# A change to a kernel

A Trainium2 kernel in raw Bass. Each change is traced through the code before it is run; then its result is given, and at the end why.

## The inputs

From the reference program:

~~~python
kernel_name = 'mk_conv_preact_d2_conv_nchw256_38b39b'
~~~

The reference program's inputs, by name, type and shape:

~~~text
x: float32 [8, 256, 64, 64]
L0_conv_w_qkv: float32 [768, 256]
L0_conv_w_kg: float32 [36, 192]
L0_conv_b_kg: float32 [36]
L0_conv_alpha: float32 []
L0_conv_beta: float32 []
L0_conv_w_proj: float32 [256, 256]
L1_conv_w_off: float32 [27, 256, 3, 3]
L1_conv_b_off: float32 [27]
L1_conv_w: float32 [256, 256, 3, 3]
~~~

## The kernel

This version passes the check below. Parts that the changes do not touch are left out, as marked.

~~~python
from contextlib import ExitStack
import concourse.bass as bass
from concourse import mybir
# ... lines 4 to 9 stand in the diff
P = 128
C = 256
H = W = 64
L = H * W
CH = 512
NCH = L // CH
RO = 8
EW = W + 2
# ... lines 18 to 24 stand in the diff
        self.sem, self.n, self.prog = sem, 0, []
    def do(self, fn, *waits, sig=True):
        if sig:
            self.n += 1
        self.prog.append((waits, fn, (self.sem, 1) if sig else None))
        return (self.sem, self.n) if sig else None
    def dma(self, fn, slot, *waits):
        slot.n += 16
        self.prog.append((waits, fn, (slot.sem, 16)))
        return (slot.sem, slot.n)
    def run(self, eng):
        seen = {}
        for waits, fn, signal in self.prog:
# ... lines 38 to 41 left out
            for name, (value, sem) in need.items():
                if seen.get(name, 0) < value:
                    seen[name] = value
                    eng.wait_ge(sem, value)
# ... lines 46 to 48 left out
class Slot:
    def __init__(self, sem):
        self.sem, self.n = sem, 0
class Ring:
    def __init__(self, items):
        self.items, self.i = items, 0
        self.free = [()] * len(items)
    def take(self):
        k = self.i % len(self.items)
# ... lines 58 to 64 stand in the diff
        def sb(name, shape, dt=F32):
            return ctx.enter_context(nc.sbuf_tensor(name, shape, dt))
# ... lines 67 to 80 stand in the diff
        s_al = sb("s_al", [P, 2])
# ... lines 82 to 92 stand in the diff
        IDX = [sb(f"IDX{i}", [P, 32 * 9], U32) for i in range(2)]
        WT = [sb(f"WT{i}", [P, 32 * 9, 4]) for i in range(2)]
        st1 = sb("st1", [P, 2, 8, 6])
        st2 = sb("st2", [P, 2, 8, 6])
        mv = sb("mv", [P, 2, 2])
# ... lines 98 to 133 stand in the diff
        def load(k, dst, src):
            return sp.dma(lambda e: e.dma_start(dst, src), d_w[k])
        w_qkv = load(0, s_wqkv[:, :, :], wqkv.rearrange("(h p) o -> p h o", p=P))
        w_kg = load(1, s_wkg[:, :, :], wkg.rearrange("m p o -> p m o"))
        w_proj = load(2, s_wproj[:, :, :], wproj.rearrange("(h p) o -> p h o", p=P))
        w_off = load(3, s_woff[:, :, :, :], woff.rearrange("(h p) t o -> p h t o", p=P))
        w_conv = load(4, s_wconv[:, :, :, :], wconv.rearrange("(h p) t o -> p h t o", p=P))
# ... lines 141 to 147 stand in the diff
        w_r1 = load(12, row[0:1, 36:63], boff)
        w_r2 = load(13, row[0:1, 63:64], alpha)
        w_r3 = load(14, row[0:1, 64:65], beta)
        b_ab = pool.do(lambda e: e.partition_broadcast(s_ab[:, :], row[0:1, 0:36]), w_r0)
        b_bo = pool.do(lambda e: e.partition_broadcast(s_bo[:, :], row[0:1, 36:63]), w_r1)
# ... lines 153 to 159 stand in the diff
            s_base[:, :, :], s_base[:, :, :], s_bo[:, 0:18].unsqueeze(1).broadcast_to([P, 4, 18]), ALU.add), w_base, b_bo)
        zeroed = []
        for i in range(2):
            for n, (dst, src) in enumerate([(T[i][0:EW, 0:C], G[0][0:EW, 0:C]),
                                            (T[i][(EH - 1) * EW:EH * EW, C:2 * C], G[0][0:EW, 0:C])]):
                zeroed.append(sp.dma(lambda e, dst=dst, src=src: e.dma_start(dst, src), d_zero[2 * i + n], m_z))
        x_in = {}
        x_free = [()] * NX
        gn1_ready, gn2_ready = {}, {}
        x1_done = {}
        table_ready, idx_ready = {}, {}
        gather_done = {}
# ... lines 172 to 178 stand in the diff
        cv_free = [()]
        v_free = [()] * NV
        unit_of = {"g": 0}
# ... lines 182 to 187 stand in the diff
        def load_x(b, c):
            k, t = xv(b, c)
            x_in[b, c] = sp.dma(lambda e: e.dma_start(
                t[:, :, :], x[b, :, :].rearrange("(h p) n -> p h n", p=P)[:, :, c * CH:(c + 1) * CH]),
                d_x[k], *x_free[k])
        def norm_finish(stats, last, dst, dst_free):
            m = [dve.do(lambda e, h=h: e.bn_aggr(mv[:, h, :], stats[:, h, :, :].rearrange("p a b -> p (a b)")), *last)
                 for h in range(2)]
            k, bank, free = MMP.take()
# ... lines 197 to 200 left out
            b = dve.do(lambda e: e.tensor_tensor(gnt[:, 2, :], gnt[:, 1, :], mv[:, :, 1], ALU.add), b)
            p2 = pe.do(lambda e: e.matmul(bank[:, 2:4], s_g8[:, :], gnt[:, 2, :], start=True, stop=True), b)
            b = dve.do(lambda e: e.tensor_scalar(gnt[:, 3, :], bank[:, 2:4], 1e-5, None, ALU.add), p2)
            MMP.free[k] = (b,)
# ... lines 205 to 279 stand in the diff
            own, top, bottom = kv_row[b, c, "own"], kv_row[b, c, "top"], kv_row[b, c, "bottom"]
# ... lines 281 to 347 stand in the diff
            su = dve.do(lambda e: e.reciprocal(sm[:, 2, :], sm[:, 1, :]), su)
            su = dve.do(lambda e: e.tensor_scalar(sm[:, 1, :], sm[:, 2, :], s_al[:, 1:2], None, ALU.mult), su)
# ... lines 350 to 397 stand in the diff
                for h in range(2):
# ... lines 399 to 425 stand in the diff
            g = gn2[b % 2]
            par = b % 2
            fill = []
# ... lines 429 to 432 left out
            for h in range(2):
# ... lines 434 to 438 left out
                if c < NCH - 1:
                    norm(h, slice(RO + 1, RO + 2), v[2][:, 0:1, :])
            for r, edge in ((0, c == 0), (RO + 1, c == NCH - 1)):
# ... lines 442 to 471 stand in the diff
                        om = pe.do(lambda e, jj=jj, h=h, g3=g3: e.matmul(
                            ob[32 * g3:32 * g3 + 32, :].rearrange("p (r w) -> p r w", w=W), s_woff[:, h, 3 * g3 + jj, :],
# ... lines 474 to 496 stand in the diff
            f = dve.do(lambda e: e.tensor_copy(pf[:, :, :], pi[:, :, :]), f)
            z = dve.do(lambda e: e.reciprocal(pm[:, :, :], pq[:, :, :]), z)
            f = dve.do(lambda e: e.tensor_tensor(pg[:, :, :], pf[:, :, :], pp[:, :, :], ALU.is_gt), f)
# ... lines 500 to 502 left out
            lv = pg[:, :, :].rearrange("p t (k s) -> p t k s", s=2)
# ... lines 504 to 522 left out
        def deform(b):
            units = [(c, t) for c in range(NCH) for t in range(9)]
            flat = [(c, t, i) for c, t in units for i in range(4)]
            got = {}
            par = b % 2
            at["n"] = 0
            def issue(upto):
                while at["n"] < min(upto, len(flat)):
                    c, t, i = flat[at["n"]]
                    s = unit_of["g"] % NG
                    unit_of["g"] += 1
                    col = (4 * c + i) * 9 + t
                    got[c, t, i] = (s, pool.dma(lambda e, s=s, col=col: e.indirect_dma_start(
                        G[s][:, :], None, T[par], bass.IndirectOffsetOnAxis(ap=IDX[par][:, col:col + 1], axis=0)),
                        d_g[s], *g_free[s], *table_ready[b], *idx_ready[b, c], *zeroed))
                    at["n"] += 1
            def contract(c, t, vts):
                for oh in range(2):
                    for h in range(2):
                        k, ev = vts[h]
                        cv = pe.do(lambda e, oh=oh, h=h, k=k: e.matmul(
                            CV[oh][:, :], s_wconv[:, h, t, oh * P:(oh + 1) * P], VT[k][:, :],
                            start=(t == 0 and h == 0), stop=(t == 8 and h == 1)),
                            ev, *cv_free[0], w_conv, sig=(oh == 1))
                        if oh == 1:
                            vt_free[k] = (cv,)
                if t == 8:
                    kx, xt = xv(b, c)
                    adds = [dve.do(lambda e, oh=oh: e.tensor_tensor(xt[:, oh, :], CV[oh][:, :], xt[:, oh, :], ALU.add), cv)
                            for oh in range(2)]
                    cv_free[0] = tuple(adds)
                    st = sp.dma(lambda e: e.dma_start(
# ... lines 555 to 605 stand in the diff
            yield from layer0(b)
            yield from offset_phase(b)
        steps = sum(1 for _ in front(0))
        for b in range(NB):
# ... lines 610 to 616 stand in the diff
            for _ in fr:
                pass
        for d in d_o:
            if d.n:
                sp.prog.append(((((d.sem), d.n),), lambda e: e.nop(), None))
        block = ctx.enter_context(nc.Block())
        @block.tensor
        def _(eng):
            pe.run(eng)
        @block.vector
        def _(eng):
            dve.run(eng)
        @block.scalar
        def _(eng):
            act.run(eng)
        @block.gpsimd
        def _(eng):
            pool.run(eng)
        @block.sync
        def _(eng):
            sp.run(eng)
def layouts(np, inputs):
    f = {k: np.asarray(v) for k, v in inputs.items()}
    nb = f["x"].shape[0]
# ... lines 641 to 651 stand in the diff
    a["beta"] = f["L0_conv_beta"].reshape(1, 1)
    a["wproj"] = np.ascontiguousarray(f["L0_conv_w_proj"].T)
    woff = np.zeros((C, 9, 32), f["L1_conv_w_off"].dtype)
# ... lines 655 to 658 left out
    p = np.arange(P)
    a["ident"] = np.eye(P, dtype=np.float32)
    a["g8"] = np.kron(np.eye(16), np.full((8, 8), 0.125)).astype(np.float32)
# ... lines 662 to 673 stand in the diff
    a["selo"] = so
    t, k = np.arange(4), np.arange(9)
    base = np.zeros((P, 4, 9, 2), np.float32)
    base[..., 0] = 2 * t[None, :, None] + (p // 64)[:, None, None] + (k // 3)[None, None, :] - 1
    base[..., 1] = (p % 64)[:, None, None] + (k % 3)[None, None, :] - 1
# ... lines 679 to 693 left out
~~~

## The check

Each version is built for the chip and then run in the instruction-level simulator with its race detector on. The run must end, and the outputs must be finite and agree with the reference within bounds. A version can fail by a data race, a semaphore race, a deadlock, NaN or inf, wrong values, a read of memory that it has not written, or a refusal by the build. The simulator fills memory that was never written with NaN and refuses most reads of bytes that still belong to an earlier tile. The race detector takes semaphore waits and drains, with what follows from them, as order. Queue order serves between TensorE's matmuls and transposes, except in the row-tile case below; on another engine it does not order a compute instruction's write after an earlier compute instruction's read, whatever the distance. It also counts as data races, when nothing orders them, two engines on one PSUM bank and 32-partition quadrant, reads included; two matmuls from different row tiles of one tiling mode into one bank and quadrant; and two Pool instructions in which different Q7 cores both read or both write the same 16 partitions, the cores being counted from each operand's start partition. A wait on an engine's compute instruction covers its earlier compute instructions. Most reads of SBUF or PSUM bytes last written under another tensor's name are refused, padding included.

## Change 1, to the kernel above

~~~diff
--- before.py
+++ after.py
@@ -4,6 +4,7 @@
 F32 = mybir.dt.float32
 U32 = mybir.dt.uint32
 I32 = mybir.dt.int32
+BF16 = mybir.dt.bfloat16
 ALU = mybir.AluOpType
 ACT = mybir.ActivationFunctionType
 AX = mybir.AxisListType
@@ -18,7 +19,7 @@
 EH = H + 1
 NE = EW * EH
 NX = 12
-NG = 6
+NG = 7
 NV = 4
 class Queue:
     def __init__(self, sem):
@@ -58,7 +59,7 @@
         self.i += 1
         return k, self.items[k], self.free[k]
 def build(nc, x, wqkv, wkg, bkg, alpha, beta, wproj, woff, boff, wconv,
-          ident, g8, z64, bsel, selo, base, out):
+          ident, g8, z64, bsel, sell, selk, selo, base, out):
     NB = x.shape[0]
     ctx = ExitStack()
     with ctx:
@@ -67,14 +68,17 @@
         def sem(name):
             return ctx.enter_context(nc.semaphore(name))
         s_wqkv = sb("s_wqkv", [P, 2, 768])
-        s_wkg = sb("s_wkg", [P, 6, 96])
+        s_wkg = sb("s_wkg", [P, 6, 32])
         s_wproj = sb("s_wproj", [P, 2, C])
         s_woff = sb("s_woff", [P, 2, 9, 32])
         s_wconv = sb("s_wconv", [P, 2, 9, C])
         s_ident = sb("s_ident", [P, P])
         s_g8 = sb("s_g8", [P, P])
         s_z64 = sb("s_z64", [P, 64])
-        s_bsel = sb("s_bsel", [96, 6, P])
+        s_bsel = sb("s_bsel", [108, 18, P], BF16)
+        s_idb = sb("s_idb", [P, P], BF16)
+        s_sell = sb("s_sell", [96, 36])
+        s_selk = sb("s_selk", [P, 36])
         s_selo = sb("s_selo", [96, 27])
         s_base = sb("s_base", [P, 4, 18])
         s_ab = sb("s_ab", [P, 36])
@@ -82,11 +86,11 @@
         s_bo = sb("s_bo", [P, 27])
         row = sb("row", [1, 72])
         X = [sb(f"X{i}", [P, 2, CH]) for i in range(NX)]
-        XN = [sb(f"XN{i}", [P, 2, CH]) for i in range(2)]
+        XN = sb("XN", [P, 2, CH])
         KV = [sb(f"KV{i}", [P, 2, 2, RO + 2, EW]) for i in range(3)]
         QB = [sb(f"QB{i}", [P, 2, CH]) for i in range(2)]
         PD = sb("PD", [P, 2, RO + 2, EW])
-        Cpos = sb("Cpos", [P, 4, 96])
+        CB = sb("CB", [P, 4, 108], BF16)
         G = [sb(f"G{i}", [P, 1024]) for i in range(NG)]
         V = [sb(f"V{i}", [P, C]) for i in range(NV)]
         VT = [sb(f"VT{i}", [P, CH]) for i in range(4)]
@@ -98,36 +102,33 @@
         gnt = sb("gnt", [P, 4, 2])
         gn1 = [sb(f"gn1_{i}", [P, 2, 2]) for i in range(2)]
         gn2 = [sb(f"gn2_{i}", [P, 2, 2]) for i in range(2)]
-        E = [sb(f"E{i}", [P, CH]) for i in range(3)]
-        PR = [sb(f"PR{i}", [P, CH]) for i in range(2)]
+        ER = Ring([sb(f"E{i}", [P, CH]) for i in range(6)])
         ACX = sb("ACX", [P, 6 * C])
         AC = ACX[:, 0:2 * CH].rearrange("p (h n) -> p h n", h=2)
-        LS = sb("LS", [96, CH])
-        KS = sb("KS", [96, CH])
-        CT = LS
+        LS = sb("LS", [P, CH])
+        CT = LS[0:108, 0:CH // 2].bitcast(BF16)
         sm = sb("sm", [P, 3, 16])
         SC = sb("SC", [P, 432])
         sd, se, sk = SC[:, 0:144], SC[:, 144:288], SC[:, 288:432]
         TT = ACX[0:88, :].rearrange("p (a c) -> p a c", c=C)
-        OM = LS
+        OM = LS[0:96, :]
         pp, pf, pg = [SC[:, i:i + 72].rearrange("p (t k) -> p t k", t=4) for i in (0, 72, 144)]
         pi = SC[:, 216:288].bitcast(I32).rearrange("p (t k) -> p t k", t=4)
         pm, pq, pix, pm0 = [SC[:, i:i + 36].rearrange("p (t k) -> p t k", t=4) for i in (288, 324, 360, 396)]
         ps = [ctx.enter_context(nc.psum_tensor(f"ps{i}", [P, CH], F32)) for i in range(8)]
         CV = ps[0:2]
         VTP = Ring(ps[2:4])
-        BCP = Ring(ps[4:6])
-        MMP = Ring(ps[6:8])
+        MMP = Ring(ps[4:8])
         T = [nc.dram_tensor(f"table{i}", [NE, 512], F32, kind="Internal").ap() for i in range(2)]
         pe = Queue(sem("pe"))
         dve = Queue(sem("dve"))
         act = Queue(sem("act"))
         pool = Queue(sem("pool"))
         sp = Queue(sem("sp"))
-        d_w = [Slot(sem(f"d_w{i}")) for i in range(15)]
+        d_w = [Slot(sem(f"d_w{i}")) for i in range(17)]
         d_zero = [Slot(sem(f"d_zero{i}")) for i in range(4)]
         d_x = [Slot(sem(f"d_x{i}")) for i in range(NX)]
-        d_xs = [Slot(sem(f"d_xs{i}")) for i in range(2)]
+        d_xs = [Slot(sem(f"d_xs{i}")) for i in range(6)]
         d_g = [Slot(sem(f"d_g{i}")) for i in range(NG)]
         d_t = [Slot(sem(f"d_t{i}")) for i in range(2)]
         d_o = [Slot(sem(f"d_o{i}")) for i in range(NX)]
@@ -141,7 +142,9 @@
         w_id = load(5, s_ident[:, :], ident)
         w_g8 = load(6, s_g8[:, :], g8)
         w_z64 = load(7, s_z64[:, :], z64)
-        w_bsel = load(8, s_bsel[:, :, :], bsel)
+        w_bsel = load(8, s_bsel[:, :, :], bsel.bitcast(BF16))
+        w_sell = load(15, s_sell[:, :], sell)
+        w_selk = load(16, s_selk[:, :], selk)
         w_selo = load(9, s_selo[:, :], selo)
         w_base = load(10, s_base[:, :, :], base)
         w_r0 = load(11, row[0:1, 0:36], bkg)
@@ -153,7 +156,7 @@
         b_al = pool.do(lambda e: e.partition_broadcast(s_al[:, :], row[0:1, 63:65]), w_r2, w_r3)
         m_pd = dve.do(lambda e: e.memset(PD[:, :, :, :], 0.0))
         m_kv = [dve.do(lambda e, i=i: e.memset(KV[i][:, :, :, :, :], 0.0)) for i in range(3)]
-        m_cp = dve.do(lambda e: e.memset(Cpos[:, :, :], 0.0))
+        c_idb = dve.do(lambda e: e.tensor_copy(s_idb[:, :], s_ident[:, :]), w_id)
         m_z = dve.do(lambda e: e.memset(G[0][:, 0:512], 0.0))
         c_ab = dve.do(lambda e: e.tensor_scalar(s_ab[:, :], s_ab[:, :], s_al[:, 0:1], None, ALU.mult), b_ab, b_al)
         c_base = dve.do(lambda e: e.tensor_tensor(
@@ -172,7 +175,7 @@
         q_free = [(), ()]
         kv_free = [(), (), ()]
         kv_row = {}
-        xn_free = [(), ()]
+        xn_free = [()]
         pd_free = [()]
         g_free = [()] * NG
         vt_free = [()] * 4
@@ -182,6 +185,7 @@
         at = {"n": 0, "stored": 0}
         phase_free = {"a": (), "o": ()}
         lerp_done = {}
+        turned, summed = {}, {}
         def xv(b, c):
             k = (b * NCH + c) % NX
             return k, X[k]
@@ -205,75 +209,75 @@
             s = act.do(lambda e: e.activation(gnt[:, 1, :], gnt[:, 3, :], ACT.Sqrt), b)
             return dve.do(lambda e: e.reciprocal(dst[:, 1, :], gnt[:, 1, :]), s)
         def stats1(b):
-            last = []
-            for c in range(NCH):
-                k = c % 2
-                r = sp.dma(lambda e, k=k, c=c: e.dma_start(
-                    XN[k][:, :, :], x[b, :, :].rearrange("(h p) n -> p h n", p=P)[:, :, c * CH:(c + 1) * CH]),
-                    d_xs[k], *xn_free[k])
-                last = [dve.do(lambda e, k=k, c=c, h=h: e.bn_stats(st1[:, h, c, :], XN[k][:, h, :]), r) for h in range(2)]
-                xn_free[k] = tuple(last)
-                yield
+            loads = {}
+            def fetch(n):
+                c, h = divmod(n, 2)
+                i, et, free = ER.take()
+                loads[n] = (i, et, sp.dma(lambda e: e.dma_start(
+                    et[:, :], x[b, h * P:(h + 1) * P, c * CH:(c + 1) * CH]), d_xs[i], *free))
+            for n in range(4):
+                fetch(n)
+            for n in range(2 * NCH):
+                c, h = divmod(n, 2)
+                i, et, r = loads[n]
+                last = [dve.do(lambda e, et=et, c=c, h=h: e.bn_stats(st1[:, h, c, :], et[:, :]), r)]
+                ER.free[i] = tuple(last)
+                if n + 4 < 2 * NCH:
+                    fetch(n + 4)
+                if h:
+                    yield
             gn1_ready[b] = norm_finish(st1, last, gn1[b % 2], ())
             yield
         def qkv(b, c):
             gi = b * NCH + c
             k, xt = xv(b, c)
             g = gn1[b % 2]
-            n = c % 2
             nr = [dve.do(lambda e, h=h: e.tensor_scalar(
-                XN[n][:, h, :], xt[:, h, :], g[:, 0, h:h + 1], g[:, 1, h:h + 1], ALU.subtract, ALU.mult),
-                x_in[b, c], gn1_ready[b], *xn_free[n]) for h in range(2)]
+                XN[:, h, :], xt[:, h, :], g[:, 0, h:h + 1], g[:, 1, h:h + 1], ALU.subtract, ALU.mult),
+                x_in[b, c], gn1_ready[b], *xn_free[0]) for h in range(2)]
             yield
             slot = KV[gi % 3]
             qs = QB[gi % 2]
             ev = []
             done = None
+            def edge(s, r):
+                return KV[s % 3][:, :, :, r, 1:W + 1].rearrange("p a h w -> p (a h) w")
             if c == 0:
-                kv_row[b, 0, "top"] = [dve.do(lambda e: e.memset(
-                    slot[:, :, :, 0, :].rearrange("p a h w -> p (a h) w"), 0.0), *kv_free[gi % 3], m_kv[gi % 3])]
-            if c == NCH - 1:
-                kv_row[b, c, "bottom"] = [dve.do(lambda e: e.memset(
-                    slot[:, :, :, RO + 1, :].rearrange("p a h w -> p (a h) w"), 0.0), *kv_free[gi % 3], m_kv[gi % 3])]
-            up, down = [], []
+                top = pool.do(lambda e: e.memset(edge(gi, 0), 0.0), *kv_free[gi % 3], m_kv[gi % 3])
+            else:
+                top = pool.do(lambda e: e.tensor_copy(edge(gi, 0), edge(gi - 1, RO)),
+                              *kv_row[b, c - 1, "own"], *kv_free[gi % 3], m_kv[gi % 3])
+            kv_row[b, c, "top"] = [top]
+            def evacuate(m, j, bank, done):
+                if m < 2:
+                    a = act.do(lambda e: e.activation(qs[:, m, :], bank[:, :], ACT.Copy), done, *q_free[gi % 2])
+                else:
+                    kv, h = m // 2 - 1, m % 2
+                    view = bank[:, :].rearrange("p (r w) -> p r w", w=W)
+                    a = act.do(lambda e: e.activation(slot[:, kv, h, 1:RO + 1, 1:W + 1], view, ACT.Copy),
+                               done, *kv_free[gi % 3], m_kv[gi % 3])
+                ev.append(a)
+                MMP.free[j] = (a,)
+            held = None
             for m in range(6):
                 j, bank, free = MMP.take()
                 for h in range(2):
                     done = pe.do(lambda e, m=m, h=h, bank=bank: e.matmul(
-                        bank[:, :], s_wqkv[:, h, m * P:(m + 1) * P], XN[n][:, h, :], start=(h == 0), stop=(h == 1)),
+                        bank[:, :], s_wqkv[:, h, m * P:(m + 1) * P], XN[:, h, :], start=(h == 0), stop=(h == 1)),
                         *nr, *free, w_qkv, sig=(h == 1))
-                if m < 2:
-                    a = act.do(lambda e, m=m, bank=bank: e.activation(qs[:, m, :], bank[:, :], ACT.Copy), done, *q_free[gi % 2])
-                    ev.append(a)
-                    MMP.free[j] = (a,)
-                else:
-                    kv, h = m // 2 - 1, m % 2
-                    view = bank[:, :].rearrange("p (r w) -> p r w", w=W)
-                    a = act.do(lambda e, kv=kv, h=h, view=view: e.activation(
-                        slot[:, kv, h, 1:RO + 1, 1:W + 1], view, ACT.Copy), done, *kv_free[gi % 3], m_kv[gi % 3])
-                    ev.append(a)
-                    last = [a]
-                    if c > 0:
-                        a = act.do(lambda e, kv=kv, h=h, view=view: e.activation(
-                            KV[(gi - 1) % 3][:, kv, h, RO + 1, 1:W + 1], view[:, 0, :], ACT.Copy),
-                            done, *kv_free[(gi - 1) % 3])
-                        up.append(a)
-                        last.append(a)
-                    if c < NCH - 1:
-                        a = act.do(lambda e, kv=kv, h=h, view=view: e.activation(
-                            KV[(gi + 1) % 3][:, kv, h, 0, 1:W + 1], view[:, RO - 1, :], ACT.Copy),
-                            done, *kv_free[(gi + 1) % 3], m_kv[(gi + 1) % 3])
-                        down.append(a)
-                        last.append(a)
-                    MMP.free[j] = tuple(last)
+                if held is not None:
+                    evacuate(*held)
+                held = (m, j, bank, done)
                 yield
-            xn_free[n] = (done,)
+            xn_free[0] = (done,)
+            evacuate(*held)
             kv_row[b, c, "own"] = ev
             if c > 0:
-                kv_row[b, c - 1, "bottom"] = up
-            if c < NCH - 1:
-                kv_row[b, c + 1, "top"] = down
-        def attend(b, c):
+                kv_row[b, c - 1, "bottom"] = [pool.do(lambda e: e.tensor_copy(edge(gi - 1, RO + 1), edge(gi, 1)), *ev)]
+            if c == NCH - 1:
+                kv_row[b, c, "bottom"] = [pool.do(lambda e: e.memset(edge(gi, RO + 1), 0.0), *kv_free[gi % 3], m_kv[gi % 3])]
+            yield
+        def scores(b, c):
             gi = b * NCH + c
             slot = KV[gi % 3]
             qs = QB[gi % 2]
@@ -281,67 +285,80 @@
             halo = [*top, *bottom]
             ready = [*own, *halo]
             vq = qs[:, :, :].rearrange("p h (r w) -> p h r w", w=W)
-            er = Ring(E)
-            er.free = list(phase_free["e"])
-            jl, lbank, lfree = MMP.take()
             units = [(3 * g + j, g, j, h) for j in range(3) for h in range(2) for g in range(3)]
-            e_last, l_last = None, None
-            for n, (t, g, j, h) in enumerate(units):
-                i, et, free = er.take()
-                e_last = dve.do(lambda e, et=et, g=g, j=j, h=h: e.tensor_tensor(
-                    et[:, :].rearrange("p (r w) -> p r w", w=W), vq[:, h, :, :],
-                    slot[:, 0, h, g:g + RO, j:j + W], ALU.mult), *ready, *free, *phase_free["o"])
-                off = 32 - (4 * j + 2 * h)
-                l_last = pe.do(lambda e, et=et, g=g, off=off, j=j, h=h: e.matmul(
-                    lbank[32 * g:32 * g + 32, :], s_z64[:, off:off + 32], et[:, :],
-                    start=(j == 0 and h == 0), stop=(j == 2 and h == 1)), e_last, *lfree, w_z64)
-                er.free[i] = (l_last,)
-                if n % 6 == 5:
-                    yield
-            phase_free["e"] = er.free
             jk, kbank, kfree = MMP.take()
             cats = [qs[:, 0, :], qs[:, 1, :]] + [slot[:, kv, h, 1:RO + 1, 1:W + 1] for kv in range(2) for h in range(2)]
             for m in range(6):
-                o = kbank[0:96, :] if m < 2 else kbank[0:96, :].rearrange("p (r w) -> p r w", w=W)
-                k_last = pe.do(lambda e, m=m, o=o: e.matmul(o, s_wkg[:, m, :], cats[m], start=(m == 0), stop=(m == 5)),
+                o = kbank[32 * (m % 4):32 * (m % 4) + 32, :]
+                if m > 1:
+                    o = o.rearrange("p (r w) -> p r w", w=W)
+                k_last = pe.do(lambda e, m=m, o=o: e.matmul(o, s_wkg[:, m, :], cats[m], start=(m < 4), stop=(m > 1)),
                                *ready, *kfree, w_kg, sig=(m == 5))
+            jl, lbank, lfree = MMP.take()
+            def logits(group):
+                for i, et, g, j, h, ev in group:
+                    off = 32 - (4 * j + 2 * h)
+                    l_last = pe.do(lambda e, et=et, g=g, off=off, j=j, h=h: e.matmul(
+                        lbank[32 * g:32 * g + 32, :], s_z64[:, off:off + 32], et[:, :],
+                        start=(j == 0 and h == 0), stop=(j == 2 and h == 1)), group[-1][5], *lfree, w_z64)
+                    ER.free[i] = (l_last,)
+                return l_last
+            group = None
+            for n in range(6):
+                new = []
+                for t, g, j, h in units[3 * n:3 * n + 3]:
+                    i, et, free = ER.take()
+                    e_last = dve.do(lambda e, et=et, g=g, j=j, h=h: e.tensor_tensor(
+                        et[:, :].rearrange("p (r w) -> p r w", w=W), vq[:, h, :, :],
+                        slot[:, 0, h, g:g + RO, j:j + W], ALU.mult), *ready, *free, *phase_free["o"])
+                    new.append((i, et, g, j, h, e_last))
+                if group is not None:
+                    logits(group)
+                group = new
+                if n == 1:
+                    ks = act.do(lambda e: e.activation(LS[:, :], kbank[:, :], ACT.Copy), k_last,
+                                *phase_free["ls"], *phase_free["o"])
+                    MMP.free[jk] = (ks,)
+                if n == 3:
+                    ju, kt, free = MMP.take()
+                    for i in range(4):
+                        tk = pe.do(lambda e, i=i: e.matmul(
+                            kt[:, 36 * i:36 * i + 36], LS[:, P * i:P * i + P], s_selk[:, :], start=True, stop=True),
+                            ks, *free, w_selk, sig=(i == 3))
+                yield
+            l_last = logits(group)
             q_free[gi % 2] = (e_last, k_last)
-            ls = act.do(lambda e: e.activation(LS[:, :], lbank[0:96, :], ACT.Copy), l_last, *phase_free["ls"], *phase_free["o"])
+            yield
+            ls = act.do(lambda e: e.activation(LS[0:96, :], lbank[0:96, :], ACT.Copy), l_last, tk)
             MMP.free[jl] = (ls,)
-            ks = act.do(lambda e: e.activation(KS[:, :], kbank[0:96, :], ACT.Copy), k_last, *phase_free["ks"])
-            MMP.free[jk] = (ks,)
             yield
             jt, lt, free = MMP.take()
             for i in range(4):
-                tl = pe.do(lambda e, i=i: e.transpose(lt[:, 96 * i:96 * i + 96], LS[:, P * i:P * i + P], s_ident[0:96, 0:96]),
-                           ls, *free, w_id, sig=(i == 3))
-            ju, kt, free = MMP.take()
-            for i in range(4):
-                tk = pe.do(lambda e, i=i: e.transpose(kt[:, 96 * i:96 * i + 96], KS[:, P * i:P * i + P], s_ident[0:96, 0:96]),
-                           ks, *free, sig=(i == 3))
-            phase_free["ks"] = (tk,)
-            yield
-            lv = lt[:, 0:384].rearrange("p (a c) -> p a c", c=32)[:, :, 0:12]
-            kv_ = kt[:, 0:384].rearrange("p (a c) -> p a c", c=32)[:, :, 0:12]
-            lr = lt[:, 0:384].rearrange("p (t g c) -> p t g c", t=4, g=3)[:, :, :, 0:12].rearrange(
-                "p t g (j h) -> p t h g j", j=3)
+                tl = pe.do(lambda e, i=i: e.matmul(
+                    lt[:, 36 * i:36 * i + 36], LS[0:96, P * i:P * i + P], s_sell[:, :], start=True, stop=True),
+                    ls, *free, w_sell, sig=(i == 3))
+            turned[b, c] = (jt, lt, tl, ju, kt, tk)
+            yield
+        def mix(b, c):
+            gi = b * NCH + c
+            slot = KV[gi % 3]
+            units = [(3 * g + j, g, j, h) for j in range(3) for h in range(2) for g in range(3)]
+            jt, lt, tl, ju, kt, tk = turned[b, c]
             def full(ap16):
                 return ap16.rearrange("p (t h) -> p t h", t=4)
-            mx = dve.do(lambda e: e.tensor_reduce(full(sm[:, 0, :]), lr, AX.XY, ALU.max), tl)
-            subs = []
-            for t in range(4):
-                subs.append(dve.do(lambda e, t=t: e.tensor_tensor(
-                    sd[:, 36 * t:36 * t + 36].rearrange("p (g j h) -> p g j h", g=3, j=3),
-                    lt[:, 96 * t:96 * t + 96].rearrange("p (g c) -> p g c", c=32)[:, :, 0:12].rearrange("p g (j h) -> p g j h", j=3),
-                    sm[:, 0, 4 * t:4 * t + 4].unsqueeze(1).unsqueeze(1).broadcast_to([P, 3, 3, 4]), ALU.subtract), mx))
-            kk = dve.do(lambda e: e.tensor_scalar(
-                sk[:, :].rearrange("p (a c) -> p a c", c=12), kv_, s_al[:, 0:1], None, ALU.mult), tk, b_al)
-            MMP.free[jt] = (subs[-1],)
+            def by_tap(ap):
+                return ap.rearrange("p (t a h) -> p t a h", t=4, h=4)
+            mx = dve.do(lambda e: e.tensor_reduce(
+                full(sm[:, 0, :]), lt[:, 0:144].rearrange("p (t a h) -> p t h a", t=4, h=4), AX.X, ALU.max), tl, *phase_free["o"])
+            sub = dve.do(lambda e: e.tensor_tensor(
+                by_tap(sd), by_tap(lt[:, 0:144]), full(sm[:, 0, :]).unsqueeze(2).broadcast_to([P, 4, 9, 4]), ALU.subtract), mx)
+            kk = dve.do(lambda e: e.scalar_tensor_tensor(
+                sk.rearrange("p (t c) -> p t c", t=4), kt[:, 0:144].rearrange("p (t c) -> p t c", t=4), s_al[:, 0:1],
+                s_ab[:, :].unsqueeze(1).broadcast_to([P, 4, 36]), ALU.mult, ALU.add), tk, b_al, c_ab)
+            MMP.free[jt] = (sub,)
             MMP.free[ju] = (kk,)
-            ex = act.do(lambda e: e.activation(se[:, :], sd[:, :], ACT.Exp), subs[-1])
-            kk = dve.do(lambda e: e.tensor_tensor(
-                sk[:, :].rearrange("p (t c) -> p t c", t=4), sk[:, :].rearrange("p (t c) -> p t c", t=4),
-                s_ab[:, :].unsqueeze(1).broadcast_to([P, 4, 36]), ALU.add), kk, c_ab)
+            yield
+            ex = act.do(lambda e: e.activation(se[:, :], sd[:, :], ACT.Exp), sub)
             yield
             su = dve.do(lambda e: e.tensor_reduce(
                 full(sm[:, 1, :]), se[:, :].rearrange("p (t a h) -> p t h a", t=4, h=4), AX.X, ALU.add), ex)
@@ -350,48 +367,67 @@
             en = dve.do(lambda e: e.tensor_tensor(
                 sd[:, :].rearrange("p (t a h) -> p t a h", t=4, h=4), se[:, :].rearrange("p (t a h) -> p t a h", t=4, h=4),
                 full(sm[:, 1, :]).unsqueeze(2).broadcast_to([P, 4, 9, 4]), ALU.mult), su)
-            cp = dve.do(lambda e: e.tensor_tensor(
-                Cpos[:, :, :].rearrange("p t (g c) -> p (t g) c", c=32)[:, :, 0:12],
-                sd[:, :].rearrange("p (a c) -> p a c", c=12), sk[:, :].rearrange("p (a c) -> p a c", c=12), ALU.add),
-                en, kk, m_cp, *phase_free["cp"])
+            cp = dve.do(lambda e: e.tensor_tensor(sd, sd, sk, ALU.add), en, kk)
+            src, spare = sd, [se, sk]
+            for n in range(3):
+                part = CB[:, :, 36 * n:36 * n + 36]
+                cp = dve.do(lambda e, part=part, src=src: e.tensor_copy(part, src.rearrange("p (t c) -> p t c", t=4)),
+                            cp, *phase_free["cp"])
+                if n < 2:
+                    rest = spare[n]
+                    cp = dve.do(lambda e, part=part, src=src, rest=rest: e.tensor_tensor(
+                        rest.rearrange("p (t c) -> p t c", t=4), src.rearrange("p (t c) -> p t c", t=4), part, ALU.subtract), cp)
+                    src = rest
             yield
             jc, cb, free = MMP.take()
+            cbb = cb[:, :].bitcast(BF16)
             for i in range(4):
-                tc = pe.do(lambda e, i=i: e.transpose(cb[0:96, P * i:P * i + P], Cpos[:, i, :], s_ident[:, :]), cp, *free, sig=(i == 3))
+                tc = pe.do(lambda e, i=i: e.transpose(cbb[0:108, P * i:P * i + P], CB[:, i, :], s_idb[:, :]), cp, c_idb, *free, sig=(i == 3))
             phase_free["cp"] = (tc,)
-            ct = act.do(lambda e: e.activation(CT[:, :], cb[0:96, :], ACT.Copy), tc)
+            yield
+            ct = act.do(lambda e: e.activation(CT[:, :], cbb[0:108, 0:CH], ACT.Copy), tc)
             MMP.free[jc] = (ct,)
             yield
             acc = [None, None]
-            pr = Ring(PR)
-            pr.free = list(phase_free["pr"])
-            for n, (t, g, j, h) in enumerate(units):
-                i, bank, free = BCP.take()
-                bc = pe.do(lambda e, g=g, j=j, h=h, bank=bank: e.matmul(
-                    bank[:, :], s_bsel[32 * g:32 * g + 32, 2 * j + h, :], CT[32 * g:32 * g + 32, :], start=True, stop=True),
-                    ct, *free, w_bsel)
-                first = acc[h] is None
-                o = AC[:, h, :]
-                if not first:
-                    k, o, pfree = pr.take()
-                    o = o[:, :]
-                else:
-                    pfree = phase_free["ac"]
-                pd = dve.do(lambda e, bank=bank, g=g, j=j, h=h, o=o: e.tensor_tensor(
-                    o.rearrange("p (r w) -> p r w", w=W), bank[:, :].rearrange("p (r w) -> p r w", w=W),
-                    slot[:, 1, h, g:g + RO, j:j + W], ALU.mult), bc, *pfree, *phase_free["o"])
-                BCP.free[i] = (pd,)
-                if first:
-                    acc[h] = pd
-                else:
-                    acc[h] = pool.do(lambda e, h=h, o=o: e.tensor_tensor(AC[:, h, :], AC[:, h, :], o, ALU.add), pd, acc[h])
-                    pr.free[k] = (acc[h],)
-                if n % 3 == 2:
-                    yield
-            phase_free["pr"] = pr.free
+            def weigh(group):
+                for i, bank, g, j, h, bc in group:
+                    first = acc[h] is None
+                    if first:
+                        o, pfree = AC[:, h, :], phase_free["ac"]
+                    else:
+                        k, et, pfree = ER.take()
+                        o = et[:, :]
+                    pd = dve.do(lambda e, bank=bank, g=g, j=j, h=h, o=o: e.tensor_tensor(
+                        o.rearrange("p (r w) -> p r w", w=W), bank[:, :].rearrange("p (r w) -> p r w", w=W),
+                        slot[:, 1, h, g:g + RO, j:j + W], ALU.mult), group[-1][5], *pfree)
+                    MMP.free[i] = (pd,)
+                    if first:
+                        acc[h] = pd
+                    else:
+                        acc[h] = pool.do(lambda e, h=h, o=o: e.tensor_tensor(AC[:, h, :], AC[:, h, :], o, ALU.add), pd, acc[h])
+                        ER.free[k] = (acc[h],)
+                return pd
+            group = None
+            for n in range(9):
+                new = []
+                for t, g, j, h in units[2 * n:2 * n + 2]:
+                    i, bank, free = MMP.take()
+                    bc = pe.do(lambda e, t=t, h=h, bank=bank: e.matmul(
+                        bank[:, :], s_bsel[:, 2 * t + h, :], CT[:, :], start=True, stop=True),
+                        ct, *free, w_bsel)
+                    new.append((i, bank, g, j, h, bc))
+                if group is not None:
+                    weigh(group)
+                group = new
+                yield
+            pd = weigh(group)
+            yield
             phase_free["ls"] = (bc,)
-            kv_free[gi % 3] = (pd, k_last)
+            kv_free[gi % 3] = (pd, *q_free[gi % 2])
+            summed[b, c] = tuple(acc)
+        def project(b, c):
             k, xt = xv(b, c)
+            acc = summed[b, c]
             last = []
             for oh in range(2):
                 i, bank, free = MMP.take()
@@ -399,27 +435,39 @@
                     pj = pe.do(lambda e, oh=oh, h=h, bank=bank: e.matmul(
                         bank[:, :], s_wproj[:, h, oh * P:(oh + 1) * P], AC[:, h, :], start=(h == 0), stop=(h == 1)),
                         *acc, *free, w_proj, sig=(h == 1))
-                a = dve.do(lambda e, oh=oh, bank=bank: e.tensor_tensor(xt[:, oh, :], bank[:, :], xt[:, oh, :], ALU.add), pj, x_in[b, c])
+                last.append((oh, i, bank, pj))
+            phase_free["ac"] = (pj,)
+            yield
+            add = []
+            for oh, i, bank, ev in last:
+                a = dve.do(lambda e, oh=oh, bank=bank: e.tensor_tensor(xt[:, oh, :], bank[:, :], xt[:, oh, :], ALU.add), ev, x_in[b, c])
                 MMP.free[i] = (a,)
-                last.append((oh, a))
-            phase_free["ac"] = (pj,)
-            last = [dve.do(lambda e, oh=oh: e.bn_stats(st2[:, oh, c, :], xt[:, oh, :]), a) for oh, a in last]
+                add.append(a)
+            last = [dve.do(lambda e, oh=oh: e.bn_stats(st2[:, oh, c, :], xt[:, oh, :]), a) for oh, a in enumerate(add)]
             x1_done[b, c] = last
-            phase_free["a"] = tuple(last) + (tc, bc, pj)
-            yield
+            yield
+        def alternate(first, second):
+            for _ in first:
+                yield
+                if next(second, "end") != "end":
+                    yield
+            yield from second
         def layer0(b):
             for c in range(2):
                 load_x(b, c)
             yield from stats1(b)
             yield from qkv(b, 0)
+            yield from qkv(b, 1)
+            before = iter(())
             for c in range(NCH):
                 if c + 2 < NCH:
                     while b * NCH + c + 2 - NX >= at["stored"]:
                         yield "later"
                     load_x(b, c + 2)
-                if c + 1 < NCH:
-                    yield from qkv(b, c + 1)
-                yield from attend(b, c)
+                yield from alternate(scores(b, c), before)
+                yield from alternate(mix(b, c), qkv(b, c + 2) if c + 2 < NCH else iter(()))
+                before = project(b, c)
+            yield from before
             gn2_ready[b] = norm_finish(st2, x1_done[b, NCH - 1], gn2[b % 2], ())
             yield
         def offsets(b, c):
@@ -442,30 +490,18 @@
                 if edge:
                     fill.append(dve.do(lambda e, r=r: e.memset(PD[:, :, r, :], 0.0), m_pd, *pd_free[0]))
             yield
-            tt = []
             flat = PD[:, :, :, :].rearrange("p h r w -> p h (r w)")
+            turned = []
             for i in range(3):
-                k, bank, free = BCP.take()
+                k, bank, free = MMP.take()
                 for s in range(2):
                     for h in range(2):
-                        at = EW + 88 * (2 * i + s)
-                        q = pe.do(lambda e, s=s, h=h, at=at, bank=bank: e.transpose(
-                            bank[0:88, (2 * s + h) * P:(2 * s + h + 1) * P], flat[:, h, at:at + 88], s_ident[:, :]),
+                        pos = EW + 88 * (2 * i + s)
+                        q = pe.do(lambda e, s=s, h=h, pos=pos, bank=bank: e.transpose(
+                            bank[0:88, (2 * s + h) * P:(2 * s + h + 1) * P], flat[:, h, pos:pos + 88], s_ident[:, :]),
                             *fill, *free, w_id, sig=(s == 1 and h == 1))
-                tt.append(act.do(lambda e, i=i, bank=bank: e.activation(
-                    TT[:, 2 * i:2 * i + 2, :].rearrange("p a c -> p (a c)"), bank[0:88, :], ACT.Copy), q, *phase_free["tt"]))
-                BCP.free[k] = (tt[-1],)
-            stored = []
-            for half in range(2):
-                at = (RO * c + 1 - half) * EW
-                dst = T[par][at:at + RO * EW, half * C:(half + 1) * C].rearrange("(a p) c -> p a c", p=88)
-                stored.append(sp.dma(lambda e, dst=dst: e.dma_start(dst, TT[:, :, :]), d_t[half],
-                                     *tt, *gather_done.get(b - 2, ())))
-            phase_free["tt"] = tuple(stored)
-            phase_free["ac"] = tuple(stored)
-            table_ready[b] = tuple(stored)
-            yield
-            j, ob, free = BCP.take()
+                turned.append((k, bank, q))
+            j, ob, free = MMP.take()
             for jj in range(3):
                 for h in range(2):
                     for g3 in range(3):
@@ -474,23 +510,40 @@
                             PD[:, h, g3:g3 + RO, jj:jj + W], start=(jj == 0 and h == 0), stop=(jj == 2 and h == 1)),
                             *fill, *free, w_off, sig=(jj == 2 and h == 1 and g3 == 2))
             pd_free[0] = (om, q)
+            yield
+            tt = []
+            for i, (k, bank, q) in enumerate(turned):
+                tt.append(act.do(lambda e, i=i, bank=bank: e.activation(
+                    TT[:, 2 * i:2 * i + 2, :].rearrange("p a c -> p (a c)"), bank[0:88, :], ACT.Copy), q, *phase_free["tt"]))
+                MMP.free[k] = (tt[-1],)
+            stored = []
+            for half in range(2):
+                pos = (RO * c + 1 - half) * EW
+                dst = T[par][pos:pos + RO * EW, half * C:(half + 1) * C].rearrange("(a p) c -> p a c", p=88)
+                stored.append(sp.dma(lambda e, dst=dst: e.dma_start(dst, TT[:, :, :]), d_t[half],
+                                     *tt, *gather_done.get(b - 2, ())))
+            phase_free["tt"] = tuple(stored)
+            phase_free["ac"] = tuple(stored)
+            table_ready[b] = tuple(stored)
             oe = act.do(lambda e: e.activation(OM[:, :], ob[0:96, :], ACT.Copy), om, *phase_free["om"])
-            BCP.free[j] = (oe,)
-            yield
-            j, tb, free = BCP.take()
+            MMP.free[j] = (oe,)
+            yield
+            j, tb, free = MMP.take()
             for i in range(4):
                 ot = pe.do(lambda e, i=i: e.matmul(tb[:, 27 * i:27 * i + 27], OM[:, P * i:P * i + P], s_selo[:, :],
                                                    start=True, stop=True), oe, *free, w_selo, sig=(i == 3))
             phase_free["om"] = (ot,)
+            yield
             tv3 = tb[:, 0:108].rearrange("p (t k) -> p t k", t=4)
             for k in range(2):
                 a = dve.do(lambda e, k=k: e.scalar_tensor_tensor(
                     pp[:, :, k:18:2], s_base[:, :, k:18:2], float(RO * c * (1 - k)), tv3[:, :, k:18:2], ALU.add, ALU.add), ot, c_base)
             z = dve.do(lambda e: e.tensor_tensor(
                 pm[:, :, :], tv3[:, :, 18:27], s_bo[:, 18:27].unsqueeze(1).broadcast_to([P, 4, 9]), ALU.add), ot, b_bo)
-            BCP.free[j] = (z,)
+            MMP.free[j] = (z,)
+            a = dve.do(lambda e: e.tensor_scalar(pp[:, :, :], pp[:, :, :], -1.0, 64.0, ALU.max, ALU.min), a)
+            yield
             z = act.do(lambda e: e.activation(pq[:, :, :], pm[:, :, :], ACT.Exp, scale=-1.0), z)
-            a = dve.do(lambda e: e.tensor_scalar(pp[:, :, :], pp[:, :, :], -1.0, 64.0, ALU.max, ALU.min), a)
             yield
             f = dve.do(lambda e: e.tensor_copy(pi[:, :, :], pp[:, :, :]), a)
             z = dve.do(lambda e: e.tensor_scalar(pq[:, :, :], pq[:, :, :], 1.0, None, ALU.add), z)
@@ -555,51 +608,72 @@
                         out[b, :, :].rearrange("(h p) n -> p h n", p=P)[:, :, c * CH:(c + 1) * CH], xt[:, :, :]), d_o[kx], *adds)
                     x_free[kx] = (st,)
                     at["stored"] += 1
-            pend = None
+            wt = WT[par]
             nv = 0
+            waiting = None
+            held = []
+            banks = {}
             issue(NG)
-            for n, (c, t) in enumerate(units):
-                wt = WT[par]
-                banks = [VTP.take() for h in range(2)]
-                tr = None
-                for pair in range(2):
-                    vs = []
-                    for i in (2 * pair, 2 * pair + 1):
-                        s, ev = got[c, t, i]
-                        col = (4 * c + i) * 9 + t
-                        k = nv % NV
-                        nv += 1
-                        a = act.do(lambda e, s=s, k=k, col=col: e.activation(
-                            V[k][:, :], G[s][:, 0:C], ACT.Copy, scale=wt[:, col, 0:1]), ev, *idx_ready[b, c], *v_free[k])
-                        vs.append([i, s, k, col, a])
-                    for q in range(1, 4):
-                        for u in vs:
-                            i, s, k, col, a = u
-                            u[4] = dve.do(lambda e, s=s, k=k, col=col, q=q: e.scalar_tensor_tensor(
-                                V[k][:, :], G[s][:, q * C:(q + 1) * C], wt[:, col, q:q + 1], V[k][:, :], ALU.mult, ALU.add), a)
-                    for i, s, k, col, a in vs:
-                        g_free[s] = (a,)
-                        for h in range(2):
-                            tr = pe.do(lambda e, i=i, h=h, k=k, bank=banks[h][1]: e.transpose(
-                                bank[:, P * i:P * i + P], V[k][:, h * P:(h + 1) * P], s_ident[:, :]),
-                                a, *banks[h][2], w_id)
-                        v_free[k] = (tr,)
-                    issue(4 * n + 2 * pair + 2 + NG)
-                lerp_done[b, c] = (a,)
-                vts = []
-                for h in range(2):
-                    k = (2 * n + h) % 4
-                    ev = act.do(lambda e, k=k, bank=banks[h][1]: e.activation(VT[k][:, :], bank[:, :], ACT.Copy), tr, *vt_free[k])
-                    VTP.free[banks[h][0]] = (ev,)
-                    vts.append((k, ev))
-                if pend is not None:
-                    contract(*pend)
-                pend = (c, t, vts)
+            def turn(u, pair, vs):
+                if pair == 0:
+                    banks[u] = [VTP.take() for h in range(2)]
+                for i, k, a in vs:
+                    for h in range(2):
+                        tr = pe.do(lambda e, i=i, h=h, k=k, bank=banks[u][h][1]: e.transpose(
+                            bank[:, P * i:P * i + P], V[k][:, h * P:(h + 1) * P], s_ident[:, :]),
+                            a, *banks[u][h][2], w_id, sig=(h == 1))
+                    v_free[k] = (tr,)
+                if pair == 1:
+                    vts = []
+                    for h in range(2):
+                        k = (2 * u + h) % 4
+                        ev = act.do(lambda e, k=k, bank=banks[u][h][1]: e.activation(VT[k][:, :], bank[:, :], ACT.Copy),
+                                    tr, *vt_free[k])
+                        VTP.free[banks[u][h][0]] = (ev,)
+                        vts.append((k, ev))
+                    held.append((*units[u], vts))
+                    if len(held) > 1:
+                        contract(*held.pop(0))
+            scaled = {}
+            def scale(m):
+                if m == 2 * len(units):
+                    return
+                u, pair = divmod(m, 2)
+                c, t = units[u]
+                for i in (2 * pair, 2 * pair + 1):
+                    s, ev = got[c, t, i]
+                    col = (4 * c + i) * 9 + t
+                    scaled[c, t, i] = act.do(lambda e, s=s, col=col: e.activation(
+                        G[s][:, 0:C], G[s][:, 0:C], ACT.Copy, scale=wt[:, col, 0:1]), ev, *idx_ready[b, c])
+            scale(0)
+            for m in range(2 * len(units)):
+                u, pair = divmod(m, 2)
+                c, t = units[u]
+                scale(m + 1)
+                vs = []
+                for i in (2 * pair, 2 * pair + 1):
+                    s = got[c, t, i][0]
+                    vs.append([i, s, nv % NV, (4 * c + i) * 9 + t, scaled[c, t, i]])
+                    nv += 1
+                for q in range(1, 4):
+                    for w in vs:
+                        i, s, k, col, a = w
+                        acc = G[s][:, 0:C] if q == 1 else V[k][:, :]
+                        w[4] = dve.do(lambda e, s=s, k=k, col=col, q=q, acc=acc: e.scalar_tensor_tensor(
+                            V[k][:, :], G[s][:, q * C:(q + 1) * C], wt[:, col, q:q + 1], acc, ALU.mult, ALU.add), a, *v_free[k])
+                        if q == 3:
+                            g_free[s] = (w[4],)
+                lerp_done[b, c] = (w[4],)
+                if waiting is not None:
+                    turn(*waiting)
+                    issue(2 * m + NG)
+                waiting = (u, pair, [(i, k, a) for i, s, k, col, a in vs])
                 yield
-            contract(*pend)
-            gather_done[b] = tuple(got[NCH - 1, 8, i][1] for i in range(4)) + (lerp_done[b, NCH - 1][0],)
-            yield
-        for key, val in (("e", [()] * 3), ("ls", ()), ("ks", ()), ("cp", ()), ("pr", [()] * 2), ("ac", ()),
+            turn(*waiting)
+            contract(*held.pop(0))
+            gather_done[b] = lerp_done[b, NCH - 1]
+            yield
+        for key, val in (("ls", ()), ("cp", ()), ("ac", ()),
                          ("tt", ()), ("om", ())):
             phase_free[key] = val
         def front(b):
@@ -610,7 +684,7 @@
             fr = front(b + 1) if b + 1 < NB else iter(())
             done = 0
             for n, _ in enumerate(deform(b)):
-                while done < (n + 1) * steps // (NCH * 9):
+                while done < (n + 1) * steps // (NCH * 18):
                     if next(fr, "later") == "later":
                         break
                     done += 1
@@ -641,11 +715,17 @@
     a = {"x": np.ascontiguousarray(f["x"]).reshape(nb, C, L)}
     a["wqkv"] = np.ascontiguousarray(f["L0_conv_w_qkv"].T)
     kg = f["L0_conv_w_kg"].reshape(4, 9, 192)
-    wkg = np.zeros((6, P, 96), kg.dtype)
+    wkg = np.zeros((6, P, 32), kg.dtype)
+    selk = np.zeros((P, 36), np.float32)
+    place = {(0, 0): 0, (1, 0): 0, (1, 1): 9, (2, 1): 0, (3, 2): 0, (4, 2): 9, (4, 3): 18, (5, 3): 18}
     for o in range(768):
         h, cc = divmod(o, 192)
+        m = o // P
         for t in range(9):
-            wkg[o // P, o % P, 32 * (t // 3) + 4 * (t % 3) + h] = kg[h, t, cc]
+            col = place[m, h] + t
+            wkg[m, o % P, col] = kg[h, t, cc]
+            selk[32 * (m % 4) + col, 4 * t + h] = 1.0
+    a["selk"] = selk
     a["wkg"] = wkg
     a["bkg"] = np.ascontiguousarray(f["L0_conv_b_kg"].reshape(4, 9).T).reshape(1, 36)
     a["alpha"] = f["L0_conv_alpha"].reshape(1, 1)
@@ -662,12 +742,15 @@
     z = np.zeros((P, 64), np.float32)
     z[p, 32 + p // 64] = 1.0
     a["z64"] = z
-    bs = np.zeros((96, 6, P), np.float32)
-    for g in range(3):
-        for j in range(3):
-            for h in range(2):
-                bs[32 * g + 4 * j + 2 * h + p // 64, 2 * j + h, p] = 1.0
-    a["bsel"] = bs
+    bs = np.zeros((3, 9, 4, 18, P), np.uint16)
+    sl = np.zeros((96, 36), np.float32)
+    for t in range(9):
+        for h in range(2):
+            bs[:, t, 2 * h + p // 64, 2 * t + h, p] = 0x3F80
+        for h in range(4):
+            sl[32 * (t // 3) + 4 * (t % 3) + h, 4 * t + h] = 1.0
+    a["bsel"] = bs.reshape(108, 18, P)
+    a["sell"] = sl
     so = np.zeros((96, 27), np.float32)
     for g in range(3):
         so[32 * g + np.arange(27), np.arange(27)] = 1.0
~~~

### Trace

1. Hunks in diff order.
- Constants: `BF16`, `NG` 6 to 7, new arguments `sell`, `selk`.
- SBUF: `s_wkg` [P,6,32], `s_bsel` bf16 [108,18,P], new `s_idb`, `s_sell`, `s_selk`; single `XN`; `CB` bf16 replaces `Cpos`; ring `ER` of six tiles replaces `E`, `PR`; `LS` [P,CH] with views `CT` (bf16) and `OM`; `KS` removed.
- PSUM: `BCP` removed, `MMP = Ring(ps[4:8])`; `d_w` 17, `d_xs` 6.
- `stats1`: loads through `ER`.
- `qkv`: delayed `evacuate`, halo rows written by Pool.
- `attend` split into `scores`, `mix`, `project`; `alternate` interleaves them; `phase_free["a"]` assignment removed.
- `offsets`: all banks from `MMP`, evacuation moved.
- `deform`: in-place `scale` on `G`, delayed `turn`, new `issue` bound, new `gather_done`.
- Pacing `NCH * 18`; layouts of `wkg`, `selk`, `bsel`, `sell`.

2. The PSUM ring. `take()` returns `self.free[k]` as it stands at the take, so a bank must have its `free` set before the fourth later take. Write n mod 4 for the position. `norm_finish` takes once, `qkv(0,0)` and `qkv(0,1)` take 12, so `scores(0,0)` starts at n=13: `kbank` 1, `lbank` 2, `kt` 3, `lt` 0. In `qkv` alone each bank is evacuated one take later, inside the allowance.

3. `alternate(mix(0,0), qkv(0,2))`, numbering segments between yields. M1 sets `MMP.free[jt]` and `[ju]`. Q1 and M2 take nothing. Q2 takes 1 (m0). Q3 takes 2 and evacuates 1. M4 takes `cb` = 3, freed by `kk` in M1. Q4 takes 0, evacuates 2. M5 sets `MMP.free[jc] = (ct,)`. Q5 takes 1, evacuates 0. M6 (n=0) takes 2 and 3. Q6 takes 0 (m4), evacuates 1. M7 (n=1) takes 1 and 2.

4. At M7 bank 2 holds `bc` of group n=0, and `weigh(group)` runs only after both takes. So `free` for bank 2 is still the evacuation of m1, and the new `bc` overwrites bank 2 before `pd` has read it, if the segment count of step 3 is right. Recount of `mix` yields: after `MMP.free[ju]`, after `ex`, after the `CB` loop, after `phase_free["cp"]`, after `MMP.free[jc]`, then nine in the loop and one after the last `weigh(group)`. That confirms M4 = `cb`, M5 = `ct`, M6 = n0, M7 = n1. Recount of `qkv`: one after `nr` (Q1), then m0..m5 are Q2..Q7, final Q8. `alternate` runs M1,Q1,M2,Q2,M3,Q3,M4,Q4,M5,Q5,M6,Q6,M7,Q7. Both agree with step 3.

5. Full take sequence from n=17: Q2 m0 bank 1, Q3 m1 bank 2, M4 `cb` bank 3, Q4 m2 bank 0, Q5 m3 bank 1, M6 banks 2, 3, Q6 m4 bank 0, M7 banks 1, 2. Counting on from M6's first take (bank 2), M7's second is exactly the fourth later take: 3, 0, 1, 2. The hunk's lines read `i, bank, free = MMP.take()` and `bc = pe.do(... ct, *free, w_bsel)` for both units, then `if group is not None: weigh(group)`. `weigh` of group 0 is traced after the second write to bank 2.

6. Consequence. Bank 2 is written by unit 0 (t=0, h=0, M6) and by unit 3 (M7, second; units run j, h, g, so unit 3 is g=0, j=0, h=1, t=0). Both are TensorE matmuls with `start=True`, served by queue order. `pd` for unit 0 waits on `group[-1][5]`, the `bc` of unit 1 only. The matmul of unit 3 waits on `ct`, `w_bsel` and the stale free of bank 2 (ACT evacuation of m1), plus bank 1's free for unit 2 (evacuation of m3). Nothing ties the DVE read `bank[:, :]` of unit 0 to the TensorE write of unit 3. Could a chain order them? Unit 3 before `pd`: `pd` waits on `bc` of unit 1 and `phase_free["ac"]`, empty on the first chunk; earlier DVE waits concern `ex` and older events. No. `pd` before unit 3: `pd` is the first DVE instruction since M3, and TensorE's waits up to unit 3 were all recorded before `pd` was traced. No. The Trainium skill, PSUM — Partial Sum Buffer, states that a TensorE write and a VectorE read on one bank and quadrant collide, and the check counts it. Two engines reach `ps[6]` unordered.

7. Does `take` hide a guard? Its printed lines are `k = self.i % len(self.items)`, `self.i += 1`, `return k, self.items[k], self.free[k]`; nothing skips a busy bank. The yields of the left-out part of `mix` (lines between `su` steps) are printed in full and contain none beyond those counted. `norm_finish` lines 197 to 200 are left out; an extra take there shifts bank numbers only, not the distance of four.

8. Continuing: Q7 takes 3 (m5) after `weigh(group 0)` freed 2 and 3, and evacuates 0. M8 takes 0 and 1; bank 1 holds unit 2, not yet weighed, with its free still m3's evacuation: a second overwrite. After `qkv` ends, pairs alternate cleanly. This repeats for c = 0..5 of every batch; c = 6, 7 have no `qkv` partner.

9. Earlier places that could fail first. `stats1`: fetch n+4 takes slot (n+4) mod 6, whose free was set at step n−2; each slot has its own `d_xs[i]`, one DMA in flight. `scores`: six `ER` tiles, two groups of three, `logits(group)` sets the frees before the next takes. `kbank` quadrants 0, 1 get m=0,4 and 1,5 with `start=(m < 4)`; quadrants 2, 3 single matmuls, all 128 partitions written before `ks`. `ls` overwrites `LS[0:96]` after `tk`.

10. Halo on Pool. `top` for c=1 reads row 8 of slot 0 after `own`; `bottom` for c−1 writes row 9 after `*ev`, which waited on `m_kv` of a later or covered DVE memset (`m_kv[1]` covers `m_kv[0]`). Both operands start at partition 0, so cores match. Slot reuse at gi=3: `qkv(0,3)` runs beside `mix(0,1)`, and `kv_free[0]` was set at the end of `mix(0,0)`.

11. Build legality. bf16 transposes write runs of 128 elements into `cbb`, even and aligned; `ct` reads bf16 from PSUM and writes SBUF. `kk` and `sub` each have one PSUM tensor input. Space: `XN` −4 KiB, `E`/`PR` +2 KiB, `KS` −2 KiB, `G` +4 KiB, `s_bsel` 3072 to 4608 B, `s_wkg` −1536 B, `CB` −672 B, small additions 544 B; net slightly below the old total. Whether the builder accepts `bsel.bitcast(BF16)` the Trainium skill does not say.

12. `deform`, briefly: `scale(m+1)` needs `got` up to flat index 2m+3; `issue(7)` covers m=0, 1, then `issue(2m+7)` after step m covers the 2m+5 of step m+1. Slot reuse of index 2m+6 is that of 2m−1, freed in step m−1. With NB > 1 it interleaves later than the fault above.

13. Weighing. The stale free in `mix` against `qkv` occurs in the first chunk of batch 0, independent of schedule, ahead of `offsets` and `deform`. Unit 0's weights would also be wrong, but the detector should flag the unordered `ps[6]` write and read first. A build refusal remains the only earlier possibility, and no printed line forces one. Forecast: a data race on a PSUM bank.

Verdict before the run: it fails with a data race (chance of passing: 4 in 100).

### Result

The version failed with a data race.

~~~text
PsumBankConflict: PSUM bank conflict (core 0): PE WRITE(ps6) and the earlier DVE READ(ps6) both use PSUM bank 6, partitions 0-31, and nothing orders them: the earlier instruction is DVE instruction #70 and engine PE is only synchronized with DVE instructions through #69.
Prior Instruction I-18494 : DVE TensorTensor wait:S[pe]>=42 out=[dt.float32@ACX_set:[[1536, 128], [1, 512]]] in=[dt.float32@ps6_set:[[512, 128], [1, 512]], dt.float32@KV0_set+1320:[[2640, 128], [66, 8], [1, 64]]] op=AluOpType.mult  update:S[dve]++1
Current Instruction I-163 :  PE Matmult out=[dt.float32@ps6_set:[[512, 128], [1, 512]]] in=[dt.bfloat16@LS_set:[[1024, 108], [1, 512]], dt.bfloat16@s_bsel_set+128:[[2304, 108], [1, 128]]] start_tensor_calc=True stop_tensor_calc=True tile_size=(128, 128) tile_position=(0, 0)  update:S[pe]++1
~~~

## Trying a fix

Steps 4 to 6 found it: `ps6` is position 2 of `MMP`; DVE #70 is unit 0's `pd`, and PE I-163 is unit 3's `bc`, with a free taken before `weigh`. Recording `weigh(group)` before the next takes supplies that wait, and mends step 8's overwrite too.

~~~diff
--- before.py
+++ after.py
@@ -410,4 +410,6 @@
             group = None
             for n in range(9):
+                if group is not None:
+                    weigh(group)
                 new = []
                 for t, g, j, h in units[2 * n:2 * n + 2]:
@@ -417,6 +419,4 @@
                         ct, *free, w_bsel)
                     new.append((i, bank, g, j, h, bc))
-                if group is not None:
-                    weigh(group)
                 group = new
                 yield
~~~

Group 0 frees positions 2 and 3 before M7 takes 1 and 2; M8 takes 0 and 1 after m4's evacuation and group 1's weighing. Queue orders stay the same and every wait names an earlier-recorded event, so no cycle arises. Recounting `scores` beside `project`, and `offsets`, shows each bank freed before its fourth later take. Offsets and the reworked `deform` have not run past this fault, so a hidden fault there is the main risk. Chance of passing: 77 in 100.

The patched version passed the check.

The run confirms the cure: the unordered access to `ps6` is gone, no other fault appears, and the outputs agree; it was not run on a chip. The first chunk's unordered access to `ps5` (step 8), mended by the same lines, had no run of its own. The only order added is the bank reuse wait. Engine queue orders and the one-group delay stay, so no part of the change is given up.

## Why change 1 failed

The deciding rule comes from the code: `take()` returns `self.free[k]` as it stands, so a bank's reader must be traced before the ring returns to that bank.

In the earlier kernel these matmuls took from `BCP`, a ring that `qkv` did not use, and `BCP.free[i] = (pd,)` was set in the iteration of the take.

A chip would be harmed if the two accesses overlap in time: the Trainium skill, PSUM — Partial Sum Buffer, says such an overlap raises `PSUM_COLLISION` and that colliding reads mostly return wrong data; not run.

The trace in hindsight. One claim proved false as stated: step 4 says the new `bc` overwrites bank 2 before `pd` has read it, but the message names the DVE read as the earlier instruction. Only the order of tracing puts the write first. Steps 5 and 6 decided it and hold. Step 2's count of one take in `norm_finish` rested partly on its left-out lines; the bank that the message names agrees with a single take there. The doubt of steps 11 and 13 about the build and `bsel.bitcast(BF16)` is settled, since the kernel built and ran. The second missing wait in step 8 holds by recount, but no run shows it or an overwrite from it, and the patched version does not have it. Step 13's wrong weights for unit 0 are not shown: they depend on timing, and in this run the read came before the write.

To carry over. When two PSUM rings are merged and generators that take from the merged ring are interleaved, list the takes in trace order and check that each bank's `free` is set by its reader before the ring returns to it. A consumer delayed by one group needs this count redone with the partner's takes included.
